# A change to a kernel

A Trainium2 kernel in raw Bass. Each change is traced through the code before it is run; then its result is given, and at the end why.

## The inputs

From the reference program:

~~~python
kernel_name = 'mk_macaron_d2_jaxref_r8_a08d59'
~~~

The reference program's inputs, by name, type and shape:

~~~text
L0_attn_x: float32 [8, 256, 256]
L0_attn_W_in: float32 [1024, 256]
L0_attn_conv_w: float32 [512, 4]
L0_attn_conv_b: float32 [512]
L0_attn_Wx: float32 [160, 512]
L0_attn_dt_ln_w: float32 [128]
L0_attn_b_ln_w: float32 [16]
L0_attn_c_ln_w: float32 [16]
L0_attn_Wdt: float32 [512, 128]
L0_attn_dt_bias: float32 [512]
L0_attn_A: float32 [512, 16]
L0_attn_D: float32 [512]
L0_attn_Wout: float32 [256, 512]
L0_ffn_gate_w: float32 [16, 256]
L0_ffn_w13: float32 [16, 352, 256]
L0_ffn_w2: float32 [16, 256, 176]
L0_ffn_sw13: float32 [704, 256]
L0_ffn_sw2: float32 [256, 352]
L1_attn_Wq: float32 [256, 256]
L1_attn_bq: float32 [256]
L1_attn_Wk: float32 [256, 256]
L1_attn_bk: float32 [256]
L1_attn_Wv: float32 [256, 256]
L1_attn_bv: float32 [256]
L1_attn_Wo: float32 [256, 256]
L1_attn_bo: float32 [256]
L1_ffn_SU_ug: float32 [256]
L1_ffn_SU_dp: float32 [1024]
L1_ffn_Wscale_ug: float32 [2048]
L1_ffn_Wscale_dp: float32 [256]
L1_ffn_W_up: float32 [1024, 256]
L1_ffn_W_gate: float32 [1024, 256]
L1_ffn_W_down: float32 [256, 1024]
~~~

## The kernel

This version passes the check below. Parts that the changes do not touch are left out, as marked.

~~~python
from contextlib import ExitStack
import numpy as np
import concourse.bass as bass
from concourse import mybir
F32 = mybir.dt.float32
F32R = mybir.dt.float32r
ALU = mybir.AluOpType
ACT = mybir.ActivationFunctionType
AX_X = mybir.AxisListType.X
P = 128
BATCH, SEQ, HID = 8, 256, 256
TOK = BATCH * SEQ
TILES = TOK // P
CHUNK = 512
# ... lines 15 to 29 left out
class Sem:
    def __init__(self, k, name, per=0, credit=0, passes=0, total=0):
        self.per, self.key = per, k.kind + name
        key = self.key
        if key in k.used:
            self.sem, self.base = k.used[key]
        else:
            self.sem, self.base = k.ctx.enter_context(k.nc.semaphore(key)), credit
            if credit:
                k.credits.append(self)
        k.used[key] = self.sem, self.base + (total or passes * per)
    def at(self, count, it=0):
        v = it * self.per + (count + self.base)
        assert not isinstance(v, int) or v > 0, (self.key, count, it)
        return v
class Kern:
    def __init__(self, nc, ctx):
        self.nc, self.ctx, self.kind, self.credits, self.used = nc, ctx, "", [], {}
        self.base = 20480
        self.psum = ctx.enter_context(nc.psum_tensor("psum", [P, 8, 512], F32))
        self.X = self.keep("X", [P, TILES, HID])
# ... lines 51 to 61 left out
        self.nm = self.keep("mean_rstd", [P, 2, 2])
# ... lines 63 to 79 left out
    def at(self, name, shape, dt, off):
        return self.nc.alloc_sbuf_tensor_at(name, list(shape), dt, offset=off)
# ... lines 82 to 96 left out
    at = tile * P
# ... lines 98 to 114 left out
class Tail:
# ... lines 116 to 171 left out
    def bank(self, p=1):
# ... lines 173 to 219 left out
    def act(self, e, c, slot):
        k, p = self.k, slot // 2
        if slot in (0, 2) and c < self.by_act:
            e.wait_ge(self.s_rs.sem, self.s_rs.at(p + 1, c))
            for j in range(2):
                m = e.activation(k.xst[:, p, j, :], k.X[:, c * 4 + 2 * p + j, :], ACT.Identity,
                                 bias=k.nm[:, p, j:j + 1], scale=k.rs[:, p, j:j + 1])
# ... lines 227 to 242 left out
        for kb in range(KB):
# ... lines 244 to 271 left out
    def choose(self, e, c, bank, part=None):
# ... lines 273 to 277 left out
        def step(ins, wait=True):
# ... lines 279 to 282 left out
        if part in (None, 0):
            over = red.unsqueeze(2).broadcast_to([P, t, NEXP])
            e.wait_ge(self.r_lg.sem, self.r_lg.at(1, c))
            logits = bank[:, 0:t * NEXP].rearrange("p (j x) -> p j x", j=t)
            step(e.tensor_reduce(red, logits, AX_X, ALU.max))
# ... lines 288 to 306 left out
        step(e.tensor_reduce(all6, lg, AX_X, ALU.add))
        step(e.tensor_scalar(all6, all6, 1e-20, None, ALU.add))
        step(e.reciprocal(inv, all6))
        step(e.tensor_tensor(lg, lg, inv.unsqueeze(2).broadcast_to([P, t, NEXP]), ALU.mult))
        assert n[0] == self.r_v.per, n[0]
    def store_gates(self, e, table, chunks=range(NCH)):
        for c in chunks:
            cols = slice(c * CHUNK, (c + 1) * CHUNK)
            e.wait_ge(self.r_cH.sem, self.r_cH.at(1, c))
            e.dma_start(table[:, cols], self.k.gate[:, cols]).then_inc(self.r_gd[c].sem, 16)
        for c in chunks:
            e.wait_ge(self.r_gd[c].sem, self.r_gd[c].at(16))
    def sync(self, e):
# ... lines 320 to 323 left out
        for p in range(2):
            e.wait_ge(self.s_add.sem, self.s_add.at(p + 1, NCH - 1))
            rows = slice((TILES - 4 + 2 * p) * P, (TILES - 2 + 2 * p) * P)
# ... lines 327 to 329 left out
    def pool(self, e, c, slot):
        if slot in (0, 2) and not self.last:
# ... lines 332 to 336 left out
            if c < self.by_act:
                e.tensor_tensor(k.rs[:, p, :], k.rs[:, p, :], k.half[:, 0:2], ALU.pow).then_inc(self.s_pw.sem, 1)
                e.wait_ge(self.s_pw.sem, self.s_pw.at(2 * p + 1, c))
                e.tensor_tensor(k.nm[:, p, :], k.mv[:, p, :, 0], k.rs[:, p, :], ALU.mult).then_inc(self.s_pw.sem, 1)
                e.wait_ge(self.s_pw.sem, self.s_pw.at(2 * p + 2, c))
                e.tensor_scalar(k.nm[:, p, :], k.nm[:, p, :], -1.0, None, ALU.mult).then_inc(self.s_rs.sem, 1)
# ... lines 343 to 375 left out
    def low(self, e, c, p):
# ... lines 377 to 380 left out
        cols = bass.ds(c * CHUNK + p * 256, 256)
        e.tensor_tensor(k.xL[:, :, cols], self.bank(p).rearrange("p (k t) -> p k t", k=KB),
                        k.xH[:, :, cols].bitcast(F32), ALU.subtract).then_inc(self.s_xL.sem, 1)
    def both(self, e, c, p):
        k, cols = self.k, bass.ds(c * CHUNK + p * 256, 256)
        e.wait_ge(self.s_fw.sem, self.s_fw.at(p + 1, c))
        e.tensor_copy(k.xH[:, :, cols], self.bank(p).rearrange("p (k t) -> p k t", k=KB)).then_inc(self.s_xH.sem, 1)
# ... lines 388 to 398 left out
class Glu:
    WCOLS = 2 * KB * P + HID
    PIECES = 5
# ... lines 402 to 412 left out
    def __init__(self, k, tag, sizes, pack, gates, before, tail, handed=False):
# ... lines 414 to 419 left out
        self.before, self.tail = before, tail
        k.kind = "glu_"
        self.steps = [(g, c, t) for g, n in enumerate(sizes) for c in range(NCH) for t in range(n)]
        self.index = {at: j for j, at in enumerate(self.steps)}
# ... lines 424 to 471 left out
    def used(self, n):
        for g, size in enumerate(self.sizes):
# ... lines 474 to 501 left out
    def piece(self, e, j):
# ... lines 503 to 506 left out
        at, cols = i % self.PIECES, slice(c * CHUNK, (c + 1) * CHUNK)
# ... lines 508 to 513 left out
        for lo, hi, x in cuts:
            row = ones if x is None else table[x, cols]
# ... lines 516 to 543 left out
    def gu(self, e, j):
# ... lines 545 to 552 left out
        cols = slice(c * CHUNK, (c + 1) * CHUNK)
        for half in range(2):
            for kb in range(KB):
                w = slice((half * KB + kb) * P, (half * KB + kb + 1) * P)
                m = three(e, k.psum[:, b + half, :], self.wH[slot][:, w], self.wL[slot][:, w],
                          k.xH[:, kb, cols], k.xL[:, kb, cols], kb == 0, kb == KB - 1)
            m.then_inc((self.s_gu if half else self.s_gs).sem, 1)
    def down(self, e, j):
# ... lines 561 to 564 left out
        w, slot, end = slice(2 * KB * P, 2 * KB * P + HID), self.tile(j) % self.G, t == self.sizes[g] - 1
        for n in range(4):
            rows = slice(n * P, (n + 1) * P)
# ... lines 568 to 754 left out
        t, ps = self.tail, self.k.psum
# ... lines 756 to 779 left out
        t, ps = self.tail, self.k.psum
# ... lines 781 to 821 left out
            t.stats(e, (j + 4) // 2, j % 2)
        for part in range(3):
            if j - part in self.TURN:
                c = self.TURN[j - part]
                t.choose(e, c, self.bank(c), part)
        if j in self.BLOCKS:
            self.prep.sums(e, self.BLOCKS[j])
        if j in self.SCALES:
            self.prep.scales(e, self.SCALES[j])
    def pool(self, e):
        for q in range(self.PAIRS):
            self.tail.pool(e, q // 2, 2 * (q % 2))
class Reentry(Entry):
    BLOCKS = SCALES = {}
    def __init__(self, tail, moe):
        self.k, self.tail, self.moe = tail.k, tail, moe
    def pe(self, e, j):
        t = self.tail
        if j == 0:
            e.wait_ge(t.s_add.sem, t.s_add.at(1, NCH - 1))
        elif j + 2 < self.PAIRS:
            e.wait_ge(t.s_xL.sem, t.s_xL.at(j % 2, (j + 2) // 2))
        if self.LOGITS.get(j) == 0:
            e.wait_ge(t.s_add.sem, t.s_add.at(2, NCH - 1))
        super().pe(e, j)
    def act(self, e, j):
        if j == 0:
            for p in range(2):
                self.tail.act(e, 1, 2 * p)
        super().act(e, j)
class Scan:
    UNITS = 2 * NST
    N = NCH * UNITS
    NBUF = 4
    LAST = {13: ("ln0", 1 - NCH), 19: ("ln1", 1 - NCH)}
    RING = 4
    BOTH = "natural_log_exp_and_others"
    BANK = 7
    ENDS = (7, 4)
    NORM = (RANK, 2 * NST)
    JOBS = {0: ("dt2", 0), 1: ("dt3", 0), 2: ("out0", -1, 0), 3: ("out0", -1, 1), 4: ("v0", 1, 0), 5: ("v0", 1, 1), 6: ("v1", 1, 0),
            7: ("v1", 1, 1), 8: ("h2", 1), 9: ("h3", 1), 10: ("out1", -1, 0), 11: ("out1", -1, 1), 12: ("v2", 1, 0), 13: ("v2", 1, 1),
            14: ("v3", 1, 0), 15: ("v3", 1, 1), 16: ("xp0", 1, 0), 17: ("xp0", 1, 1), 18: ("ms0", 1),
            20: ("dt0", 1), 21: ("dt1", 1), 22: ("xp1", 1, 0), 23: ("xp1", 1, 1), 24: ("ms1", 1),
            25: ("g2", 0), 26: ("g3", 0), 27: ("g0", 1), 29: ("h0", 2), 30: ("h1", 2), 31: ("g1", 1)}
    START = {2: ("h0", 1), 3: ("h1", 1), 10: ("g0", 0), 11: ("g1", 0)}
    DIAG = {0: (0,), 1: (1,), 19: (2, 3)}
    def __init__(self, k, tag, ins, before, tail, table):
        self.k, self.ins, self.before, self.tail, self.table = k, ins, before, tail, table
        k.kind = tag
        self.s_load, self.s_wh, self.s_wl = Sem(k, "load"), Sem(k, "wh"), Sem(k, "wl")
        self.s_one, self.s_zero, self.s_diag = Sem(k, "one"), Sem(k, "zero"), Sem(k, "diag")
        self.s_hin, self.s_hp = Sem(k, "hin"), Sem(k, "hp")
        self.s_cv, self.s_u = Sem(k, "cv"), Sem(k, "u")
        self.s_gin, self.s_sg = Sem(k, "gin"), Sem(k, "sg")
        self.s_xp, self.s_sq, self.s_xw = Sem(k, "xp"), Sem(k, "sq"), Sem(k, "xw")
        self.s_ms, self.s_ln, self.s_rt, self.s_nm = Sem(k, "ms"), Sem(k, "ln"), Sem(k, "rt"), Sem(k, "nm")
        self.s_bH, self.s_bc, self.s_kept = Sem(k, "bH"), Sem(k, "bc"), Sem(k, "kept")
        self.s_B = [Sem(k, f"B{i}") for i in range(self.RING)]
        self.s_dt, self.s_abs, self.s_relu, self.s_e = Sem(k, "dt"), Sem(k, "abs"), Sem(k, "relu"), Sem(k, "e")
        self.s_w, self.s_w1, self.s_l = Sem(k, "w"), Sem(k, "w1"), Sem(k, "l")
        self.s_t, self.s_lost = Sem(k, "t"), Sem(k, "lost")
        self.s_delta, self.s_dtu, self.s_Du = Sem(k, "delta"), Sem(k, "dtu"), Sem(k, "Du")
        self.s_dA, self.s_m, self.s_scan = Sem(k, "dA"), Sem(k, "m"), Sem(k, "scan")
        self.s_C, self.s_z, self.s_y, self.s_yg = Sem(k, "C"), Sem(k, "z"), Sem(k, "y"), Sem(k, "yg")
        self.s_o, self.s_tap, self.s_b0 = Sem(k, "o"), Sem(k, "tap"), Sem(k, "b0")
        self.s_tap0 = Sem(k, "tap0")
        tail.by_act, tail.s_pw = 2, Sem(k, "pw", 4, passes=NCH)
        self.prior, last = {}, ("b0", 0)
        for q in range(self.N):
            it = self.job(q)
            if it and it[2] != 1:
                self.prior[it[0:2]], last = last, it[0:2]
        self.prior["out0", NCH - 1], self.prior["out1", NCH - 1] = last, None
        a = Arena(k, tag)
        new = a.new
        W = KB * 2 * IN
        self.sq = [new(f"squares{i}", [n, CHUNK]) for i, n in enumerate(self.NORM)]
        self.wt = [new(f"weighted{i}", [n, CHUNK]) for i, n in enumerate(self.NORM)]
        self.u01 = new("u01", [P, 2, CHUNK])
        self.u23 = [new("u23", [P, 2, CHUNK])]
        self.ln = new("log", [P, 2, CHUNK])
        self.u23.append(new("u23b", [P, 2, CHUNK]))
        self.sg = new("silu_gate", [P, IB, CHUNK])
        self.delta, self.dtu = new("delta", [P, IB, CHUNK]), new("delta_u", [P, IB, CHUNK])
        self.st = [new(f"state{i}", [P, 2, CHUNK]) for i in range(self.NBUF)]
# ... lines 908 to 910 left out
        at = a.off
# ... lines 912 to 916 left out
        self.hp = new("conv_in", [P, 2, 2, SEQ + KCONV - 1])
# ... lines 918 to 939 left out
    def job(self, q):
        c, r = divmod(q, self.UNITS)
        name, ahead, *half = self.JOBS.get(r, (None, 0))
        if c == NCH - 1 and r in self.LAST:
            name, ahead, *half = self.LAST[r]
        if c == 0 and r in self.START:
            name, ahead, *half = self.START[r]
# ... lines 947 to 984 left out
    def early(self, e):
        e.wait_ge(self.s_load.sem, 16 * self.LOADS)
        w, step = self.raw.shape[1] // 4, self.PACE
        for n in range(4):
            if n % 2 == 0:
                e.wait_ge(self.prev.s_hL.sem, self.prev.s_hL.at(step + 1))
                step += 1
            e.tensor_copy(self.wH[:, n * w:(n + 1) * w], self.raw[:, n * w:(n + 1) * w]).then_inc(self.s_wh.sem, 1)
        e.wait_ge(self.s_wh.sem, self.s_wh.at(4))
        for n in range(4):
            if n % 2 == 0:
                e.wait_ge(self.prev.s_hL.sem, self.prev.s_hL.at(step + 1))
                step += 1
            e.tensor_tensor(self.wL[:, n * w:(n + 1) * w], self.raw[:, n * w:(n + 1) * w],
                            self.wH[:, n * w:(n + 1) * w].bitcast(F32), ALU.subtract).then_inc(self.s_wl.sem, 1)
        e.memset(self.mean[0][:], 1.0 / RANK).then_inc(self.s_one.sem, 1)
        e.memset(self.eps[:], EPS).then_inc(self.s_one.sem, 1)
        e.memset(self.hp[:, :, :, 0:KCONV - 1], 0.0).then_inc(self.s_one.sem, 1)
        for m in range(IB):
            e.wait_ge(self.prev.s_hL.sem, self.prev.s_hL.at(step + 1))
            step += 1
            for tap in range(KCONV):
                e.tensor_scalar(self.taps[:, m, tap, :], self.k.ident[:], self.cw[:, m, tap:tap + 1], None,
                                ALU.mult).then_inc(self.s_diag.sem, 1)
        for m in range(IB):
            e.tensor_scalar(self.Dd[:, m, :], self.k.ident[:], self.D[:, m:m + 1], None,
                            ALU.mult).then_inc(self.s_diag.sem, 1)
    def pool(self, e):
        def inputs(q):
# ... lines 1014 to 1021 left out
            e.tensor_tensor(self.st[q % self.NBUF][:], self.dtu[:, 2 * h:2 * h + 2, :],
                            self.Bs[:, q % self.RING, :].unsqueeze(1).broadcast_to([P, 2, CHUNK]),
# ... lines 1024 to 1059 left out
    def lost(self, e, c, h):
        b, m = 2 * c + h, slice(2 * h, 2 * h + 2)
# ... lines 1062 to 1064 left out
    def step(self, e, c, h):
        b, m = 2 * c + h, slice(2 * h, 2 * h + 2)
# ... lines 1067 to 1069 left out
    def times_u(self, e, c, h):
        b, m = 2 * c + h, slice(2 * h, 2 * h + 2)
# ... lines 1072 to 1080 left out
    def first_steps(self, e):
        m = slice(0, 2)
# ... lines 1083 to 1115 left out
    def tensor(self, e):
        k, ps = self.k, self.k.psum
        def project(c, m, bank):
            cols = slice(c * CHUNK, (c + 1) * CHUNK)
            self.before.ready(e, c)
            for kb in range(KB):
                w = slice(kb * 2 * IN + m * P, kb * 2 * IN + (m + 1) * P)
                x = three(e, ps[:, bank, :], self.wH[:, w], self.wL[:, w], k.xH[:, kb, cols], k.xL[:, kb, cols],
                          kb == 0, kb == KB - 1)
            return x
        def conv(c, m, bank, part):
            e.wait_ge(self.s_hp.sem, self.s_hp.at(4 * c + m + 1))
            for tap in range(2 * part, 2 * part + 2):
                x = e.matmul(ps[:, bank, :].rearrange("p (s t) -> p s t", s=2), self.taps[:, m, tap, :],
                             self.hp[:, m % 2, :, tap:tap + SEQ], start=(tap == 0), stop=(tap == KCONV - 1))
# ... lines 1131 to 1148 left out
        def output(c, p, bank, part):
            e.wait_ge(self.s_yg.sem, self.s_yg.at(2 * c + 2))
            for j in range(2) if part is None else (part,):
                rows = slice((2 * p + j) * P, (2 * p + j + 1) * P)
# ... lines 1153 to 1179 left out
        def begin():
# ... lines 1181 to 1186 left out
            for ib in range(IB):
                e.wait_ge(self.s_u.sem, self.s_u.at(ib + 1))
                for i, (a, n) in enumerate(((0, RANK), (RANK, 2 * NST))):
# ... lines 1190 to 1202 left out
            e.matmul(ps[:, self.BANK, :], self.pick[:, 0:1].broadcast_to([P, P]), self.bc[:, 0, :], start=True,
                     stop=True).then_inc(self.s_b0.sem, 1)
            e.wait_ge(self.s_relu.sem, self.s_relu.at(2))
        def spread(q):
# ... lines 1207 to 1210 left out
            e.matmul(ps[:, 6, :], self.pick[:, x:x + 1].broadcast_to([P, P]), self.bc[:, c % 2, :], start=True,
# ... lines 1212 to 1234 left out
        for i, bank in enumerate(self.ENDS):
# ... lines 1236 to 1238 left out
    def scalar(self, e):
        k, ps = self.k, self.k.psum
# ... lines 1241 to 1243 left out
        def first_tap(i):
            e.wait_ge(self.s_hp.sem, self.s_hp.at(i + 1))
            e.activation(self.u(0, i).rearrange("p (s t) -> p s t", s=2), self.hp[:, i % 2, :, 0:SEQ], ACT.Copy,
# ... lines 1247 to 1342 left out
        for it, bank in ((("h0", 0), 0), (("h1", 0), 1), (("v0", 0), None), (("h2", 0), 2), (("v1", 0), None),
# ... lines 1344 to 1376 left out
    def vector(self, e):
        k, ps = self.k, self.k.psum
        def convolve(i):
# ... lines 1380 to 1382 left out
            for tap in range(1, KCONV):
                x, w = self.hp[:, i % 2, :, tap:tap + SEQ], self.cw[:, i, tap:tap + 1]
# ... lines 1385 to 1394 left out
        def weigh(q):
# ... lines 1396 to 1398 left out
            e.tensor_tensor(st[:], st[:], ps[:, 6, :].unsqueeze(1).broadcast_to([P, 2, CHUNK]), ALU.mult).then_inc(self.s_z.sem, 1)
        def gate(c, h):
            b, m = 2 * c + h, slice(2 * h, 2 * h + 2)
# ... lines 1402 to 1406 left out
        def add(c, p, bank=self.BANK):
# ... lines 1408 to 1418 left out
        for b in range(2):
            e.tensor_copy(self.bc[64:P, b, :], self.eye[64:P, 0:1].broadcast_to([64, CHUNK]))
# ... lines 1421 to 1437 left out
        e.tensor_tensor(self.st[0][:], self.dtu[:, 0:2, :], ps[:, self.BANK, :].unsqueeze(1).broadcast_to([P, 2, CHUNK]),
                        ALU.mult).then_inc(self.s_m.sem, 1)
        for q in range(self.N):
            c, r = divmod(q, self.UNITS)
            scan(q)
            if c and r in (5, 13):
                add(c - 1, 0 if r == 5 else 1)
            if c == NCH - 1 and r in (15, 21):
                low(0, r // 21)
            weigh(q)
            if q and r % NST == 0:
                gate((q - 1) // self.UNITS, 0 if r else 1)
            if c == NCH - 1 and r in (5, 13):
                self.tail.stats(e, 0, int(r == 13))
        gate(NCH - 1, 1)
        for p in range(2):
            self.tail.stats(e, 1, p)
        for p in range(2):
            add(NCH - 1, p, self.ENDS[p])
        if not self.next:
            self.tail.final(self.tail.dve, e)
class Attention:
    UNITS = 8
    N = NCH * UNITS
    ROWS = 3 * HD + 2
    PAIRS = HEADS // 2
    JOBS = {(0, 1): ("v1", 0), (1, 1): ("q0", 1), (2, 0): ("ln0", -1), (2, 1): ("k0", 1), (3, 1): ("out1", -1),
            (4, 1): ("q1", 1), (5, 1): ("k1", 1), (6, 0): ("ln1", -1), (6, 1): ("v0", 1), (7, 1): ("out0", 0)}
    BANK, NORM = 7, 5
    def __init__(self, k, tag, ins, before, tail, rows, fixed):
        self.k, self.ins, self.before, self.tail = k, ins, before, tail
        self.rows, self.fixed = rows, fixed
        k.kind = tag
        self.s_load, self.s_wh, self.s_wl = Sem(k, "load"), Sem(k, "wh"), Sem(k, "wl")
        self.s_fix, self.s_kept, self.s_fill = Sem(k, "fix"), Sem(k, "kept"), Sem(k, "fill")
        self.s_one, self.s_bo = Sem(k, "one"), Sem(k, "bo")
        self.s_in, self.s_hi, self.s_lo = Sem(k, "in"), Sem(k, "hi"), Sem(k, "lo")
        self.s_row = [Sem(k, f"row{i}") for i in range(2)]
        self.s_stack = [[Sem(k, f"stack{i}_{kb}") for kb in range(KB)] for i in range(2)]
        self.s_SA, self.s_S, self.s_nA, self.s_nB = Sem(k, "SA"), Sem(k, "S"), Sem(k, "nA"), Sem(k, "nB")
        self.s_left = Sem(k, "left")
        self.s_eA, self.s_exp, self.s_rec = Sem(k, "eA"), Sem(k, "exp"), Sem(k, "rec")
        self.s_p, self.s_T = Sem(k, "p"), Sem(k, "T")
        self.s_pt01, self.s_pt2, self.s_pv = Sem(k, "pt01"), Sem(k, "pt2"), Sem(k, "pv")
        self.s_vp, self.s_v = Sem(k, "vp"), Sem(k, "v")
        self.s_oH, self.s_oL, self.s_out = Sem(k, "oH"), Sem(k, "oL"), Sem(k, "out")
        self.prior, last = {}, ("v1", 0)
        for c in range(NCH):
            for u in range(self.UNITS):
                for slot in range(2):
                    job = self.job(c, u, slot)
                    if job and job[0][0:2] != "ln":
                        self.prior[job], last = last, job
        self.prior["out1", NCH - 1] = last
        a = Arena(k, tag)
        new = a.new
        self.pt = new("pT", [P, 2, 3, CHUNK])
        self.p0, self.p1 = new("p0", [P, 3, 4, P]), new("p1", [P, 3, 4, SEQ])
        self.v = new("v", [P, 4, self.PAIRS, 3 * HD])
        assert a.off <= k.arena + Glu.FFN_LOW
        a.off = k.arena + Glu.FFN_LOW
        self.st = [new(f"stack{i}", [P, KB, 4, CHUNK], F32R) for i in range(2)]
        W = KB * HID
        self.wH, self.wL = new("w_hi", [P, 4 * W], F32R), new("w_lo", [P, 4 * W], F32R)
        assert a.off <= Glu.early_at(k)
        a.off = Glu.ffn_raw_at(k)
        self.raw, self.mraw = new("w_raw", [P, 4 * W]), new("mask_raw", [P, P])
        assert a.off <= k.nc.sbuf_usable_end
        own = Arena(k, tag)
        own.off = k.gate_at
        new = own.new
        self.mask, self.one = new("mask", [P, P], F32R), new("ident_r", [P, P], F32R)
        self.bo = new("bo", [P, HID])
        self.bq, self.bk, self.bv = new("bq", [P, KB]), new("bk", [P, KB]), new("bv", [P, KB])
        self.bqs = new("bq_scaled", [P, KB])
        self.nm = new("neg_max", [P, 3, 8])
        self.sum, self.rec = new("p_sum", [P, 3, 8]), new("recip", [P, 3, 8])
        assert own.off <= k.gate_at + 4 * TOK
        acc = Arena(k, tag)
        acc.off = k.acc_at
        self.fix = [acc.new(n, [64, CHUNK], t) for n, t in (("fix", F32), ("fix_hi", F32R), ("fix_lo", F32R))]
# ... lines 1519 to 1522 left out
    def job(self, c, u, slot):
        name, ahead = self.JOBS.get((u, slot), (None, 0))
        if not name or name == "v1" and c == 0 or name == "out1" and c == 0 or c + ahead >= NCH:
# ... lines 1526 to 1531 left out
    def head(self, y, g):
        half, x = y // 2, 2 * g + y % 2
        return slice(64 * half, 64 * half + self.ROWS), x
    def weight(self, which, kb):
        at = (which * KB + kb) * HID
# ... lines 1537 to 1544 left out
        tail, c = self.norm_of(c)
        tail.home = self.k.psum[:, self.NORM, :]
        {"pe": tail.pe, "both": tail.both}[part](e, c, slot)
        tail.home = None
    def load(self, e):
        i = self.ins
        for n, w in enumerate(("Wq", "Wk", "Wv", "Wo")):
            e.dma_start(self.raw[:, n * KB * HID:(n + 1) * KB * HID], i[w]).then_inc(self.s_load.sem, 16)
        for dst, name in ((self.mraw, "mask"), (self.bq, "bq"), (self.bk, "bk"), (self.bv, "bv"), (self.fix[0], "fixed")):
            e.dma_start(dst[:], i[name]).then_inc(self.s_load.sem, 16)
        e.dma_start(self.bo[:], i["bo"].partition_broadcast(P)).then_inc(self.s_load.sem, 16)
    def sync(self, e):
        self.prev.prev.freed(e)
        e.wait_ge(self.prev.s_wH.sem, self.prev.s_wH.at(FFN_TILES))
        e.wait_ge(self.prev.s_wL.sem, self.prev.s_wL.at(FFN_TILES))
        self.load(e)
        e.wait_ge(self.s_fix.sem, self.s_fix.at(2))
        for i in range(2):
            e.dma_start(self.fixed[i], self.fix[1 + i][:].bitcast(F32)).then_inc(self.s_kept.sem, 16)
        e.wait_ge(self.s_kept.sem, self.s_kept.at(32))
        for kb in range(KB):
            for half in range(2):
                r = 64 * half + 3 * HD
                e.dma_start(self.st[0][r:r + 2, kb, :, :].bitcast(F32),
                            self.fixed[0][32:34, :].unsqueeze(1).broadcast_to([2, 4, CHUNK])
                            ).then_inc(self.s_fill.sem, 16)
                for i in range(2):
                    rows = self.fixed[i][8 * kb:8 * kb + 8, :].rearrange("(m two) t -> two m t", two=2)
                    e.dma_start(self.st[1][r + i:r + i + 1, kb, :, :].bitcast(F32),
                                rows[half:half + 1, :, :]).then_inc(self.s_fill.sem, 16)
        for c in range(NCH):
            for kb in range(KB):
                n = KB * c + kb
                for i in range(2):
                    e.wait_ge(self.s_lo.sem, self.s_lo.at(2 * n + i + 1))
                    for part, tile in enumerate((self.stH, self.stL)):
                        e.dma_start(self.rows[part, i, c, kb * P:(kb + 1) * P, :],
                                    tile[:, i, :].bitcast(F32)).then_inc(self.s_row[i].sem, 16)
                for i in range(2):
                    e.wait_ge(self.s_row[i].sem, self.s_row[i].at(32 * (n + 1)))
                    if c and i == 0:
                        e.wait_ge(self.s_S.sem, self.s_S.at(8 * (c - 1) + 4 * kb + 4))
                    for part, r in zip(((0, 1, 0), (0, 0, 1))[i], (0, HD, 2 * HD)):
                        src = self.rows[part, i, c, kb * P:(kb + 1) * P, :].rearrange("(m h d) t -> h d m t", h=2, d=HD)
                        for half in range(2):
                            at = 64 * half + r
                            e.dma_start(self.st[i][at:at + HD, kb, :, :].bitcast(F32), src[half]).then_inc(self.s_stack[i][kb].sem, 16)
        if self.tail.last:
            self.tail.sync(e)
    def pool(self, e):
        def bias(c):
            e.wait_ge(self.before.s_xs.sem, self.before.s_xs.at(2, c))
            x = self.k.X[:, 4 * c:4 * c + 4, :]
            e.tensor_tensor(x, x, self.bo[:].unsqueeze(1).broadcast_to([P, 4, HID]), ALU.add).then_inc(self.s_bo.sem, 1)
        def divide(n):
            e.wait_ge(self.s_rec.sem, self.s_rec.at(n + 1))
            r = n % 3
            for at, p, w in ((0, self.p0[:, r, :, :], P), (4, self.p1[:, r, :, :], SEQ)):
                m = e.tensor_tensor(p, p, self.rec[:, r, at:at + 4].unsqueeze(2).broadcast_to([P, 4, w]), ALU.mult)
            m.then_inc(self.s_p.sem, 1)
        e.wait_ge(self.s_load.sem, self.s_load.at(16 * self.LOADS))
        for c in range(NCH - 1):
            bias(c)
        self.prev.freed(e)
        e.memset(self.v[:], 0.0).then_inc(self.s_one.sem, 1)
        divide(0)
        for n in range(self.N):
            c, u = divmod(n, self.UNITS)
            if n + 1 < self.N:
                divide(n + 1)
            if u in (0, 4):
                tail, tc = self.norm_of(c - 1)
                tail.pool(e, tc, u // 2)
            if c == 0 and u == 6:
                bias(NCH - 1)
    def vacant(self, e, job):
        name, c = self.prior[job]
        n = int(name[-1])
        if name in ("q0", "k0", "q1", "k1"):
            e.wait_ge(self.s_lo.sem, self.s_lo.at(self.block(name, c) + 1))
        elif name in ("v0", "v1"):
            e.wait_ge(self.s_v.sem, self.s_v.at(2 * c + n + 1))
        else:
# ... lines 1628 to 1631 left out
    def project(self, e, name, c, bank):
        k, which, kb = self.k, "qk".index(name[0]), int(name[1])
        cols = slice(c * CHUNK, (c + 1) * CHUNK)
        self.before.ready(e, c)
        for b in range(KB):
            wH, wL = (w[:, kb * P:(kb + 1) * P] for w in self.weight(which, b))
            m = three(e, k.psum[:, bank, :], wH, wL, k.xH[:, b, cols], k.xL[:, b, cols], b == 0, b == KB - 1)
# ... lines 1639 to 1647 left out
    def tensor(self, e):
        k, ps = self.k, self.k.psum
        def values(c, p, bank):
            self.before.ready(e, c)
            for j in range(2):
                cols = slice(c * CHUNK + (2 * p + j) * P, c * CHUNK + (2 * p + j + 1) * P)
                for b in range(KB):
                    m = three(e, ps[:, bank, j * HID:(j + 1) * HID], k.xH[:, b, cols], k.xL[:, b, cols],
                              *self.weight(2, b), j == 0 and b == 0, j == 1 and b == KB - 1)
            m.then_inc(self.s_vp.sem, 1)
        def output(c, p):
            e.wait_ge(self.s_oL.sem, self.s_oL.at(4 * c + p + 3))
            for j in range(2):
                cols = slice((2 * p + j) * P, (2 * p + j + 1) * P)
                for b in range(KB):
                    m = three(e, ps[:, self.BANK, j * HID:(j + 1) * HID], self.oH[:, b, cols], self.oL[:, b, cols],
                              *self.weight(3, b), j == 0 and b == 0, j == 1 and b == KB - 1)
            m.then_inc(self.s_out.sem, 1)
        def job(c, u, slot):
            it = self.job(c, u, slot)
            if not it:
                return
            self.vacant(e, it)
            name, c = it
            n = int(name[-1])
            if name[0] in "qk":
                self.project(e, name, c, self.BANK)
            elif name[0] == "v":
                values(c, n, self.BANK)
            else:
                output(c, n)
        def norm(c, u, n):
            it = self.job(c, u, 0)
            if it:
                e.wait_ge(self.s_pt2.sem, self.s_pt2.at(n))
                self.guest("pe", e, it[1], 2 * int(it[0][-1]) + 1)
            return it
        def scores(n):
            c, kb, b, g = self.unit(n)
            if n % 4 == 0:
                for i in range(2):
                    e.wait_ge(self.s_stack[i][kb].sem, self.s_stack[i][kb].at(96 * (c + 1)))
            if n:
                e.wait_ge(self.s_eA.sem, self.s_eA.at(n))
            q, kk = self.st
            def early(y):
                r, x = self.head(y, g)
                return e.matmul(ps[:, 0, y * P:(y + 1) * P], q[r, kb, x, b * SEQ:b * SEQ + P],
                                kk[r, kb, x, b * SEQ:b * SEQ + P], start=False, stop=(y == 3))
            def late(y):
                r, x = self.head(y, g)
                return e.matmul(ps[:, 1 + y // 2, y % 2 * SEQ:(y % 2 + 1) * SEQ], q[r, kb, x, b * SEQ + P:(b + 1) * SEQ],
                                kk[r, kb, x, b * SEQ:(b + 1) * SEQ], start=(y % 2 == 0), stop=False)
            def masked():
                e.matmul(ps[:, 0, :].rearrange("p (x t) -> p x t", x=4), self.one[:],
                         self.mask[:].unsqueeze(1).broadcast_to([P, 4, P]), start=True, stop=False)
            masked()
            if n:
                e.wait_ge(self.s_exp.sem, self.s_exp.at(n))
            early(0)
            late(2)
            early(1).then_inc(self.s_left.sem, 1)
            late(3)
            late(0)
            e.wait_ge(self.s_left.sem, self.s_left.at(n + 1))
            early(2)
            late(1)
            early(3).then_inc(self.s_SA.sem, 1)
            for y in range(2):
                m = e.matmul(ps[:, 1 + y, :].rearrange("p (x t) -> p x t", x=2)[:, :, P:], self.one[:],
                             self.mask[:].unsqueeze(1).broadcast_to([P, 2, P]), start=False, stop=True)
            m.then_inc(self.s_S.sem, 1)
        def turn(n, groups, norm):
            e.wait_ge(self.s_p.sem, self.s_p.at(n + 1))
            if norm and 2 in groups:
                tail, tc = self.norm_of(norm[1])
                e.wait_ge(tail.s_xL.sem, tail.s_xL.at(int(norm[0][-1]) + 1, tc))
            for t in groups:
                if n and t < 2:
                    e.wait_ge(self.s_pt01.sem, self.s_pt01.at(2 * n - 1 + t))
                elif n:
                    e.wait_ge(self.s_pt2.sem, self.s_pt2.at(n))
                for x in range(4):
                    if t == 2:
                        block = self.p1[:, n % 3, x, P:]
                    elif x % 2:
                        block = self.p1[:, n % 3, 2 * t + x // 2, 0:P]
                    else:
                        block = self.p0[:, n % 3, 2 * t + x // 2, :]
                    m = e.transpose(ps[:, 3 + t, x * P:(x + 1) * P], block, k.ident[:])
                m.then_inc(self.s_T.sem, 1)
        def weigh(n):
            c, kb, b, g = self.unit(n)
            e.wait_ge(self.s_v.sem, self.s_v.at(2 * c + b + 1))
            if n > 1 and g == 0:
                e.wait_ge(self.s_oL.sem, self.s_oL.at(n // 2))
            for t in range(2):
                for x in range(4):
                    if t == 0 and x % 2 == 0:
                        e.wait_ge(self.s_pt01.sem, self.s_pt01.at(2 * n + x // 2 + 1))
                    elif x == 0:
                        e.wait_ge(self.s_pt2.sem, self.s_pt2.at(n + 1))
                    v = self.v[:, 2 * b + t, 4 * kb + x, g * HD:(g + 2) * HD]
                    at = 32 * x
                    if t == 0:
                        m = e.matmul(ps[at:at + 32, 6, 0:SEQ], v, self.pt[:, n % 2, x // 2, x % 2 * SEQ:(x % 2 + 1) * SEQ],
                                     start=(g == 0), stop=False)
                    else:
                        m = e.matmul(ps[at:at + 32, 6, P:SEQ], v, self.pt[:, n % 2, 2, x * P:(x + 1) * P],
                                     start=False, stop=(g == 1))
            m.then_inc(self.s_pv.sem, 1)
        e.wait_ge(self.s_fill.sem, self.s_fill.at(16 * 6 * KB))
# ... lines 1760 to 1796 left out
    def beside_dve(self, e, j):
        W = KB * HID
        if j == 13:
            e.wait_ge(self.s_load.sem, self.s_load.at(16 * self.LOADS))
            e.tensor_scalar(self.bqs[:], self.bq[:], HD ** -0.5, None, ALU.mult)
            e.tensor_copy(self.mask[:], self.mraw[:])
            e.tensor_copy(self.one[:], self.k.ident[:])
# ... lines 1804 to 1818 left out
        n, i, kb = self.block(name, c), "qk".index(name[0]), int(name[1])
        e.wait_ge(self.s_in.sem, self.s_in.at(n + 1))
        if n >= 2:
            e.wait_ge(self.s_row[i].sem, self.s_row[i].at(32 * (n // 2)))
        bias = (self.bqs, self.bk)[i]
        e.activation(self.stH[:, i, :], self.k.psum[:, bank, :], ACT.Identity,
                     bias=bias[:, kb:kb + 1]).then_inc(self.s_hi.sem, 1)
    def rows_lo(self, e, name, c, bank):
        n, i, kb = self.block(name, c), "qk".index(name[0]), int(name[1])
        e.wait_ge(self.s_hi.sem, self.s_hi.at(n + 1))
        bias = (self.bqs, self.bk)[i]
        e.scalar_tensor_tensor(self.stL[:, i, :], self.k.psum[:, bank, :], bias[:, kb:kb + 1],
                               self.stH[:, i, :].bitcast(F32), ALU.add, ALU.subtract).then_inc(self.s_lo.sem, 1)
    def scalar(self, e):
        k, ps = self.k, self.k.psum
        def values_out(c, p, bank):
            e.wait_ge(self.s_vp.sem, self.s_vp.at(2 * c + p + 1))
            if c:
                e.wait_ge(self.s_pv.sem, self.s_pv.at(8 * c - 2 + 2 * p))
            else:
                e.wait_ge(self.s_one.sem, self.s_one.at(1))
            v = self.v[:, 2 * p:2 * p + 2, :, :].rearrange("p a m (z d) -> p (a m) z d", d=HD)[:, :, 0:3:2, :]
            e.activation(v, ps[:, bank, :].rearrange("p (a z d) -> p a z d", z=2, d=HD), ACT.Copy).then_inc(self.s_v.sem, 1)
        def out_hi(m):
            c, kb, b, _ = self.unit(2 * m + 1)
            e.wait_ge(self.s_pv.sem, self.s_pv.at(2 * m + 2))
            if c:
                e.wait_ge(self.s_out.sem, self.s_out.at(2 * c - 1 + b))
            e.activation(self.oH[:, kb, b * SEQ:(b + 1) * SEQ], ps[:, 6, 0:SEQ], ACT.Identity,
                         bias=self.bv[:, kb:kb + 1]).then_inc(self.s_oH.sem, 1)
        def job(c, u, slot):
            it = self.job(c, u, slot)
            if not it:
                return
            name, c = it
            n = int(name[-1])
            if name[0] in "qk":
                self.rows_hi(e, name, c, self.BANK)
            elif name[0] == "v":
                values_out(c, n, self.BANK)
        def exps(n, part):
            if part == 0:
                e.wait_ge(self.s_nA.sem, self.s_nA.at(n + 1))
                if n >= 3:
                    e.wait_ge(self.s_T.sem, self.s_T.at(3 * n - 6))
                    e.wait_ge(self.s_rec.sem, self.s_rec.at(n - 2))
                for x in range(4):
                    m = e.activation(self.p0[:, n % 3, x, :], ps[:, 0, x * P:(x + 1) * P], ACT.Exp,
                                     bias=self.nm[:, n % 3, x:x + 1], accum_out=self.sum[:, n % 3, x:x + 1])
                m.then_inc(self.s_eA.sem, 1)
                return
            e.wait_ge(self.s_nB.sem, self.s_nB.at(n + 1))
            for x in range(4):
                m = e.activation(self.p1[:, n % 3, x, :], ps[:, 1 + x // 2, x % 2 * SEQ:(x % 2 + 1) * SEQ], ACT.Exp,
                                 bias=self.nm[:, n % 3, 4 + x:5 + x], accum_out=self.sum[:, n % 3, 4 + x:5 + x])
            m.then_inc(self.s_exp.sem, 1)
        def keep(n, t):
            e.wait_ge(self.s_T.sem, self.s_T.at(3 * n + t + 1))
            if n > 1:
                e.wait_ge(self.s_pv.sem, self.s_pv.at(n - 1))
            e.activation(self.pt[:, n % 2, t, :], ps[:, 3 + t, :], ACT.Copy).then_inc(self.s_pt01.sem, 1)
        self.prev.freed(e)
        exps(0, 0)
        exps(0, 1)
        self.rows_hi(e, "q1", 0, 3)
        self.rows_hi(e, "k1", 0, 4)
        exps(1, 0)
        exps(1, 1)
        values_out(0, 0, 5)
        values_out(0, 1, self.BANK)
        for n in range(self.N):
            c, u = divmod(n, self.UNITS)
            if n + 2 < self.N:
                exps(n + 2, 0)
                exps(n + 2, 1)
            if n == self.N - 2:
                self.next.early_hi(e, 0)
                keep(n, 0)
                keep(n, 1)
            if n and n % 2 == 0:
                out_hi(n // 2 - 1)
            job(c, u, 1)
            if n != self.N - 2:
                keep(n, 0)
                keep(n, 1)
        self.next.early_hi(e, 1)
        out_hi(self.N // 2 - 1)
    def vector(self, e):
        k, ps = self.k, self.k.psum
        def out_lo(m):
            c, kb, b, _ = self.unit(2 * m + 1)
            e.wait_ge(self.s_oH.sem, self.s_oH.at(m + 1))
            at = slice(b * SEQ, (b + 1) * SEQ)
            e.scalar_tensor_tensor(self.oL[:, kb, at], ps[:, 6, 0:SEQ], self.bv[:, kb:kb + 1],
                                   self.oH[:, kb, at].bitcast(F32), ALU.add, ALU.subtract).then_inc(self.s_oL.sem, 1)
        def add(c, p):
            e.wait_ge(self.s_out.sem, self.s_out.at(2 * c + p + 1))
            e.wait_ge(self.s_bo.sem, self.s_bo.at(c + 1))
            x = k.X[:, 4 * c + 2 * p:4 * c + 2 * p + 2, :].rearrange("p j f -> p (j f)")
            e.tensor_tensor(x, x, ps[:, self.BANK, :], ALU.add).then_inc(self.tail.s_add.sem, 1)
        def job(c, u, slot):
            it = self.job(c, u, slot)
            if not it:
                return
            name, c = it
            n = int(name[-1])
            if name[0] in "qk":
                self.rows_lo(e, name, c, self.BANK)
            elif name[0:3] == "out":
                add(c, n)
            elif name[0:2] == "ln":
                self.guest("both", e, c, n)
        def first(n):
            e.wait_ge(self.s_SA.sem, self.s_SA.at(n + 1))
            e.tensor_reduce(self.nm[:, n % 3, 0:4], ps[:, 0, :].rearrange("p (x t) -> p x t", x=4), AX_X,
                            ALU.max, negate=True).then_inc(self.s_nA.sem, 1)
        def second(n):
            e.wait_ge(self.s_S.sem, self.s_S.at(n + 1))
            e.tensor_reduce(self.nm[:, n % 3, 4:8], ps[:, 1:3, :].rearrange("p b (x t) -> p (b x) t", x=2), AX_X,
                            ALU.max, negate=True).then_inc(self.s_nB.sem, 1)
        def recip(n):
            e.wait_ge(self.s_exp.sem, self.s_exp.at(n + 1))
            if n >= 3:
                e.wait_ge(self.s_p.sem, self.s_p.at(n - 2))
            e.reciprocal(self.rec[:, n % 3, :], self.sum[:, n % 3, :]).then_inc(self.s_rec.sem, 1)
        def keep(n):
            e.wait_ge(self.s_T.sem, self.s_T.at(3 * n + 3))
            if n > 1:
                e.wait_ge(self.s_pv.sem, self.s_pv.at(n - 1))
            e.tensor_copy(self.pt[:, n % 2, 2, :], ps[:, 5, :]).then_inc(self.s_pt2.sem, 1)
        def norm(c, u):
            tail, tc = self.norm_of(c - 1)
            if u in (0, 4):
                tail.stats(e, tc, u // 4)
            if u in (1, 5):
                tail.norm(e, tc, u // 4)
        first(0)
        second(0)
        self.rows_lo(e, "q1", 0, 3)
        self.rows_lo(e, "k1", 0, 4)
        first(1)
        second(1)
        recip(0)
        for n in range(self.N):
            c, u = divmod(n, self.UNITS)
            if n + 1 < self.N:
                recip(n + 1)
            if n + 2 < self.N:
                first(n + 2)
            if n + 2 < self.N:
                second(n + 2)
            norm(c, u)
            job(c, u, 0)
            keep(n)
            if n and n % 2 == 0:
                out_lo(n // 2 - 1)
            job(c, u, 1)
            if n == self.N - 2:
                self.next.early_lo(e, 0)
        self.next.early_lo(e, 1)
        out_lo(self.N // 2 - 1)
        add(NCH - 1, 1)
class Prep:
# ... lines 1982 to 2051 left out
    def sums(self, e, n):
# ... lines 2053 to 2062 left out
        for kb, op in enumerate((ALU.add, ALU.subtract)):
# ... lines 2064 to 2066 left out
        for kb in range(KB):
# ... lines 2068 to 2071 left out
    def pool(self, e):
        step = self.PACE
        e.wait_ge(self.s_ev.sem, self.s_ev.at(self.NB + 2))
        for stage, h in enumerate((1, 2, 4)):
# ... lines 2076 to 2080 left out
            for to, op in enumerate((ALU.add, ALU.subtract)):
                e.wait_ge(self.moe.s_hL.sem, self.moe.s_hL.at(step + 1))
                step += 1
                for x in range(2):
                    rows, cols = (slice(x * n, (x + 1) * n), slice(0, f)) if h < 4 else (slice(0, 1), slice(x * f, (x + 1) * f))
                    e.tensor_tensor(b[:, rows, to, cols], a[:, rows, 0, cols], a[:, rows, 1, cols],
# ... lines 2087 to 2095 left out
        for t in range(0, FFN_TILES, 2):
# ... lines 2097 to 2099 left out
            e.tensor_tensor(self.d[1][:, t:t + 2, :], self.d[1][:, t:t + 2, :],
                            self.cd[:].unsqueeze(1).broadcast_to([P, 2, HID]), ALU.mult).then_inc(self.s_d.sem, 1)
def program(nc, ins, out, stages=6):
    with ExitStack() as ctx:
# ... lines 2104 to 2109 left out
        rows = nc.dram_tensor("attn_rows", [2, 2, NCH, HID, CHUNK], F32, kind="Internal").ap()
# ... lines 2111 to 2161 left out
        def _(e):
# ... lines 2163 to 2166 left out
            parts[1].early(e)
# ... lines 2168 to 2190 left out
def layout(inputs):
# ... lines 2192 to 2233 left out
    fixed[:HEADS] = np.tile(-slopes[:, None] * (SEQ - 1 - np.arange(SEQ, dtype=f32))[None, :], (1, 2))
    fixed[32:] = 1.0
    out["fixed"] = fixed
    out["mask"] = np.where(np.arange(P)[None, :] > np.arange(P)[:, None], MASKED, 0.0).astype(f32)
# ... lines 2238 to 2248 left out
def kernel(**inputs):
# ... lines 2250 to 2255 left out
    out = nc.dram_tensor("out", [BATCH, SEQ, HID], F32, kind="ExternalOutput").ap()
    program(nc, ins, out)
    return run_bass_kernel_spmd(nc, [arrays], core_ids=[0]).results[0]["out"]
~~~

## The check

Each version is built for the chip and then run in the instruction-level simulator with its race detector on. The run must end, and the outputs must be finite and agree with the reference within bounds. A version can fail by a data race, a semaphore race, a deadlock, NaN or inf, wrong values, a read of memory that it has not written, or a refusal by the build. The simulator fills memory that was never written with NaN and refuses most reads of bytes that still belong to an earlier tile.

## Change 1, to the kernel above

~~~diff
--- before.py
+++ after.py
@@ -1475,7 +1475,6 @@
         self.s_row = [Sem(k, f"row{i}") for i in range(2)]
         self.s_stack = [[Sem(k, f"stack{i}_{kb}") for kb in range(KB)] for i in range(2)]
         self.s_SA, self.s_S, self.s_nA, self.s_nB = Sem(k, "SA"), Sem(k, "S"), Sem(k, "nA"), Sem(k, "nB")
-        self.s_left = Sem(k, "left")
         self.s_eA, self.s_exp, self.s_rec = Sem(k, "eA"), Sem(k, "exp"), Sem(k, "rec")
         self.s_p, self.s_T = Sem(k, "p"), Sem(k, "T")
         self.s_pt01, self.s_pt2, self.s_pv = Sem(k, "pt01"), Sem(k, "pt2"), Sem(k, "pv")
@@ -1583,7 +1582,7 @@
                 for i in range(2):
                     e.wait_ge(self.s_row[i].sem, self.s_row[i].at(32 * (n + 1)))
                     if c and i == 0:
-                        e.wait_ge(self.s_S.sem, self.s_S.at(8 * (c - 1) + 4 * kb + 4))
+                        e.wait_ge(self.s_S.sem, self.s_S.at(16 * (c - 1) + 8 * kb + 8))
                     for part, r in zip(((0, 1, 0), (0, 0, 1))[i], (0, HD, 2 * HD)):
                         src = self.rows[part, i, c, kb * P:(kb + 1) * P, :].rearrange("(m h d) t -> h d m t", h=2, d=HD)
                         for half in range(2):
@@ -1693,30 +1692,29 @@
             def early(y):
                 r, x = self.head(y, g)
                 return e.matmul(ps[:, 0, y * P:(y + 1) * P], q[r, kb, x, b * SEQ:b * SEQ + P],
-                                kk[r, kb, x, b * SEQ:b * SEQ + P], start=False, stop=(y == 3))
+                                kk[r, kb, x, b * SEQ:b * SEQ + P], start=False, stop=(y % 2 == 1))
             def late(y):
                 r, x = self.head(y, g)
                 return e.matmul(ps[:, 1 + y // 2, y % 2 * SEQ:(y % 2 + 1) * SEQ], q[r, kb, x, b * SEQ + P:(b + 1) * SEQ],
                                 kk[r, kb, x, b * SEQ:(b + 1) * SEQ], start=(y % 2 == 0), stop=False)
-            def masked():
-                e.matmul(ps[:, 0, :].rearrange("p (x t) -> p x t", x=4), self.one[:],
-                         self.mask[:].unsqueeze(1).broadcast_to([P, 4, P]), start=True, stop=False)
-            masked()
+            def masked(bank, cols, start):
+                return e.matmul(ps[:, bank, :].rearrange("p (x t) -> p x t", t=P)[:, cols, :], self.one[:],
+                                self.mask[:].unsqueeze(1).broadcast_to([P, 2, P]), start=start, stop=not start)
+            masked(0, slice(2, 4), True)
             if n:
                 e.wait_ge(self.s_exp.sem, self.s_exp.at(n))
+            early(2)
+            late(0)
+            early(3).then_inc(self.s_SA.sem, 1)
+            late(1)
+            masked(1, slice(1, 4, 2), False).then_inc(self.s_S.sem, 1)
+            e.wait_ge(self.s_SA.sem, self.s_SA.at(2 * n + 1))
+            masked(0, slice(0, 2), True)
             early(0)
             late(2)
-            early(1).then_inc(self.s_left.sem, 1)
+            early(1).then_inc(self.s_SA.sem, 1)
             late(3)
-            late(0)
-            e.wait_ge(self.s_left.sem, self.s_left.at(n + 1))
-            early(2)
-            late(1)
-            early(3).then_inc(self.s_SA.sem, 1)
-            for y in range(2):
-                m = e.matmul(ps[:, 1 + y, :].rearrange("p (x t) -> p x t", x=2)[:, :, P:], self.one[:],
-                             self.mask[:].unsqueeze(1).broadcast_to([P, 2, P]), start=False, stop=True)
-            m.then_inc(self.s_S.sem, 1)
+            masked(2, slice(1, 4, 2), False).then_inc(self.s_S.sem, 1)
         def turn(n, groups, norm):
             e.wait_ge(self.s_p.sem, self.s_p.at(n + 1))
             if norm and 2 in groups:
@@ -1858,17 +1856,19 @@
                 values_out(c, n, self.BANK)
         def exps(n, part):
             if part == 0:
-                e.wait_ge(self.s_nA.sem, self.s_nA.at(n + 1))
                 if n >= 3:
                     e.wait_ge(self.s_T.sem, self.s_T.at(3 * n - 6))
                     e.wait_ge(self.s_rec.sem, self.s_rec.at(n - 2))
-                for x in range(4):
+                for x in (2, 3, 0, 1):
+                    if x % 2 == 0:
+                        e.wait_ge(self.s_nA.sem, self.s_nA.at(2 * n + (1 if x else 2)))
                     m = e.activation(self.p0[:, n % 3, x, :], ps[:, 0, x * P:(x + 1) * P], ACT.Exp,
                                      bias=self.nm[:, n % 3, x:x + 1], accum_out=self.sum[:, n % 3, x:x + 1])
                 m.then_inc(self.s_eA.sem, 1)
                 return
-            e.wait_ge(self.s_nB.sem, self.s_nB.at(n + 1))
             for x in range(4):
+                if x % 2 == 0:
+                    e.wait_ge(self.s_nB.sem, self.s_nB.at(2 * n + x // 2 + 1))
                 m = e.activation(self.p1[:, n % 3, x, :], ps[:, 1 + x // 2, x % 2 * SEQ:(x % 2 + 1) * SEQ], ACT.Exp,
                                  bias=self.nm[:, n % 3, 4 + x:5 + x], accum_out=self.sum[:, n % 3, 4 + x:5 + x])
             m.then_inc(self.s_exp.sem, 1)
@@ -1929,13 +1929,15 @@
             elif name[0:2] == "ln":
                 self.guest("both", e, c, n)
         def first(n):
-            e.wait_ge(self.s_SA.sem, self.s_SA.at(n + 1))
-            e.tensor_reduce(self.nm[:, n % 3, 0:4], ps[:, 0, :].rearrange("p (x t) -> p x t", x=4), AX_X,
-                            ALU.max, negate=True).then_inc(self.s_nA.sem, 1)
+            for i, x in enumerate((2, 0)):
+                e.wait_ge(self.s_SA.sem, self.s_SA.at(2 * n + i + 1))
+                e.tensor_reduce(self.nm[:, n % 3, x:x + 2], ps[:, 0, x * P:(x + 2) * P].rearrange("p (x t) -> p x t", x=2),
+                                AX_X, ALU.max, negate=True).then_inc(self.s_nA.sem, 1)
         def second(n):
-            e.wait_ge(self.s_S.sem, self.s_S.at(n + 1))
-            e.tensor_reduce(self.nm[:, n % 3, 4:8], ps[:, 1:3, :].rearrange("p b (x t) -> p (b x) t", x=2), AX_X,
-                            ALU.max, negate=True).then_inc(self.s_nB.sem, 1)
+            for i in range(2):
+                e.wait_ge(self.s_S.sem, self.s_S.at(2 * n + i + 1))
+                e.tensor_reduce(self.nm[:, n % 3, 4 + 2 * i:6 + 2 * i], ps[:, 1 + i, :].rearrange("p (x t) -> p x t", x=2),
+                                AX_X, ALU.max, negate=True).then_inc(self.s_nB.sem, 1)
         def recip(n):
             e.wait_ge(self.s_exp.sem, self.s_exp.at(n + 1))
             if n >= 3:
~~~

### Trace

1. Hunks in order.
- `s_left` is removed.
- Sync: the `s_S` threshold before refilling `self.st[0]` becomes 16(c-1)+8kb+8.
- `scores(n)`: bank 0 is filled in two halves, columns 256:512 and then 0:256, each with its own `start=True` mask matmul. Banks 1 and 2 get their masks separately. `s_SA` and `s_S` each rise by two per unit.
- `exps(n, 0)`: block order 2, 3, 0, 1, with waits on `s_nA` at 2n+1 and 2n+2. `exps(n, 1)`: waits on `s_nB` at 2n+1 and 2n+2.
- `first` and `second` on the Vector engine: two reductions each, with one increment per half.

2. Removed semaphore. The printed users of `s_left` were `early(1).then_inc(self.s_left.sem, 1)` and `wait_ge(self.s_left.sem, ...)`, and both go. Its job was to separate heads 0/1 (`head` gives rows starting at 0) from heads 2/3 (rows starting at 64) when they write bank 0. In the new order `early(2)` and `early(3)` come first, then `e.wait_ge(self.s_SA.sem, self.s_SA.at(2 * n + 1))`, and only then `early(0)` and `early(1)`. The increment sits on `early(3)` itself, so the row-64 writes are complete before any row-0 write to bank 0. The two row tiles stay apart. `late(0)` and `late(1)` write bank 1 from rows 0. `late(2)` and `late(3)` write bank 2 from rows 64. No bank is shared between row tiles in flight there.

3. Counts by hand. For n=0, `s_SA` reaches 1 (after early(3)) and 2 (after early(1)), and `s_S` reaches 1 (bank 1) and 2 (bank 2). For n=9, the values are 19 and 20. For n=31 (N = NCH*8 with TOK/CHUNK = 4 chunks), they are 63 and 64. `first(n)` waits 2n+1 then 2n+2, and `second(n)` the same on `s_S`. `s_nA` and `s_nB` rise by two per unit, and `exps` waits 2n+1 for blocks 2, 3 (`1 if x else 2` with x=2) and 2n+2 for blocks 0, 1. All agree. Only PE increments `s_SA` and `s_S` in the printed lines, and matmuls complete in program order, so each threshold names one instruction.

4. Sync threshold. For c=1, kb=0 the wait is 8: units n=0..3 give 8 increments of `s_S`. For kb=1 it is 16, after n=7. For c=3, kb=1 it is 32+8+8=48, after n=23. The last increment of a unit is on `masked(2, ...)`, issued after `late(3)` and after all the `early` reads, so the old stacks have been read. This closes.

5. Mask shapes and accumulation. Viewing a bank as four blocks of 128, `slice(2, 4)` is columns 256:512, `slice(0, 2)` is 0:256, and `slice(1, 4, 2)` is blocks 1 and 3, the same columns as the old `[:, :, P:]`. The operand count is 2 by 128 on both sides. In bank 0 the second `start=True` clears the written bits of the whole 2 KiB bank but not data. Does anything accumulate later on columns 256:512? `early(2)` and `early(3)` are already complete, so their sums stand. `early(0)` and `early(1)` find the bits set by `masked(0, slice(0, 2), True)` and add. In bank 1 `late(0)` starts, `late(1)` finds clear bits and overwrites, and the mask then adds. Bank 2 is alike. The values would be right.

6. Who else touches bank 0 while its second half is being filled? After `early(3)` makes `s_SA` equal 2n+1, the Vector engine passes `self.s_SA.at(2 * n + i + 1)` with i=0 and reads `ps[:, 0, 256:512]` in `tensor_reduce`. The same value releases the PE wait, and PE then writes bank 0, columns 0:256, with `masked(0, slice(0, 2), True)`, `early(0)` and `early(1)`. For n=0: value 1 releases both. PE does not wait on `s_nA` anywhere in `scores`. The next wait of PE related to this bank is `s_eA.at(n)` at the start of the following unit, which is too late. In the other direction the reduction waits only for 2n+1, not 2n+2. So the read and the three writes are unordered.

7. Does the disjointness of columns help? The output of each is all 128 partitions, so every quadrant of bank 0 is in both. The Trainium skill's PSUM page states that a TensorE write and a VectorE read on one bank and quadrant collide even at disjoint columns, that the hardware does not arbitrate, and that the guard must be by bank and quadrant, not address. A column split is no guard. The fault recurs at every n, for example n=9, where value 19 releases both.

8. ScalarE on bank 0. `exps(n, 0)` with x=2 waits only for `s_nA` 2n+1, then reads columns 256:384 and 384:512. Nothing orders this with PE's `early(0)` and `early(1)`, nor with the Vector engine's second reduction of columns 0:256, which waits `s_SA` 2n+2. That gives a ScalarE read against a PE write and against a VectorE read in the same bank. The same page counts reads against reads as collisions too. In the old version `s_SA` came after the last `early`, `s_nA` after the one reduction, and `s_eA` before the next `masked()`, so bank 0 passed strictly from engine to engine.

9. Banks 1 and 2. `s_S` 2n+1 comes after the last write to bank 1, and PE goes on to banks 0 and 2 only. The Vector engine reads bank 1 then bank 2, each after its own increment. ScalarE reads bank 1 after `s_nB` 2n+1 while the Vector engine may read bank 2, which is another bank. The next unit's `late(0)` follows `s_exp.at(n)`. These are clean.

10. Other order questions. `m.then_inc(self.s_eA.sem, 1)` now sits on x=1, the last in ScalarE order; the queue is FIFO and all of bank 0 is then read. `self.nm[:, n % 3, ...]` is rewritten three units later, after `recip(n - 1)` on the same queue waited for `s_exp`, so the old readers are done. Is there a cycle? PE's only new wait is on its own earlier `early(3)`, so none appears. Lines 1760 to 1796, the rest of the PE loop, are left out, and nothing is assumed of them; no call order there can put a wait inside `scores`.

11. Weighing. Numbers, counts and progress hold. The bank 0 overlap of steps 6 and 8 is unordered on every unit, starting at n=0, and the check counts an unordered PSUM bank conflict as a race. The first to be met should be the first reduction in `first(0)` against PE's second mask or `early(0)`. The residual doubt is whether the detector works per bank or per byte. The forecast is a data race.

Verdict before the run: it fails with a data race (chance of passing: 10 in 100).

### Result

The version failed with a data race.

~~~text
PsumBankConflict: PSUM bank conflict (core 0): PE WRITE(psum) and the earlier DVE READ(psum) both use PSUM bank 0, partitions 0-31, and nothing orders them: the earlier instruction is DVE instruction #1523 and engine PE is only synchronized with DVE instructions through #1520.
Prior Instruction I-6586 : DVE TensorReduce wait:S[attn_SA]>=1 out=[dt.float32@attn_neg_max_190_set+2:[[24, 128], [1, 2]]] in=[dt.float32@psum_set+256:[[4096, 128], [128, 2], [1, 128]]] op=AluOpType.max axis=AxisListType.X negate=True  update:S[attn_nA]++1
Current Instruction I-18450 :  PE Matmult wait:S[attn_SA]>=1 out=[dt.float32@psum_set:[[4096, 128], [1, 256]]] in=[dt.float32r@attn_mask_183_set:[[128, 128], [0, 2], [1, 128]], dt.float32r@attn_ident_r_184_set:[[128, 128], [1, 128]]] start_tensor_calc=True stop_tensor_calc=False tile_size=(128, 128) tile_position=(0, 0) 
~~~

## Trying a fix

Steps 6 and 7 found this: DVE #1523, I-6586, reads columns 256:512 of bank 0; PE I-18450 is the second mask; both pass `attn_SA>=1`. Step 8's ScalarE reads need the same cure. Later reader waits suffice; a PE wait on `s_nA` rests on left-out call order.

~~~diff
--- before.py
+++ after.py
@@ -1860,7 +1860,6 @@
                     e.wait_ge(self.s_T.sem, self.s_T.at(3 * n - 6))
                     e.wait_ge(self.s_rec.sem, self.s_rec.at(n - 2))
+                e.wait_ge(self.s_nA.sem, self.s_nA.at(2 * n + 2))
                 for x in (2, 3, 0, 1):
-                    if x % 2 == 0:
-                        e.wait_ge(self.s_nA.sem, self.s_nA.at(2 * n + (1 if x else 2)))
                     m = e.activation(self.p0[:, n % 3, x, :], ps[:, 0, x * P:(x + 1) * P], ACT.Exp,
                                      bias=self.nm[:, n % 3, x:x + 1], accum_out=self.sum[:, n % 3, x:x + 1])
@@ -1930,6 +1929,6 @@
                 self.guest("both", e, c, n)
         def first(n):
-            for i, x in enumerate((2, 0)):
-                e.wait_ge(self.s_SA.sem, self.s_SA.at(2 * n + i + 1))
+            e.wait_ge(self.s_SA.sem, self.s_SA.at(2 * n + 2))
+            for x in (2, 0):
                 e.tensor_reduce(self.nm[:, n % 3, x:x + 2], ps[:, 0, x * P:(x + 2) * P].rearrange("p (x t) -> p x t", x=2),
                                 AX_X, ALU.max, negate=True).then_inc(self.s_nA.sem, 1)
~~~

Bank 0 now passes whole from PE to DVE at `s_SA` 2n+2, to ScalarE at `s_nA` 2n+2, and back at `s_eA`. Counts stay two per unit, and PE gains no wait, so no new cycle appears. The split masks, the reversed order and the per-bank reductions remain. A left-out user of the doubled counts, or a second fault in banks 1 and 2, is the remaining risk; a pass is likely. Chance of passing: 88 in 100.

The patched version passed the check.

By the printed lines bank 0 is now handed over whole between engines, and the pass agrees with that, so the patch cures the fault; it was not run on a chip. The Vector engine gives up its early reduction of columns 256:512 and ScalarE its early exponentials in bank 0; the early handover of bank 1 stays. The ScalarE hunk, for step 8's overlap, was not tested alone, and no run reported that overlap.

## Why change 1 failed

The rule is in the Trainium skill's PSUM page: accesses of two engines are kept apart by bank and quadrant, so an order is needed even between disjoint columns. Before the change one `s_SA` increment after the last `early` supplied it. A run on a chip would go wrong where the two overlap in time: the page measured a TensorE write with a VectorE read at disjoint columns as a collision error, with mostly wrong data read. A chip was not run.

The trace in hindsight. Steps 6 and 7 decided it and hold. One detail of step 6 is off by one: the unit after n waits `self.s_eA.at(n + 1)`, and the `s_exp` wait named in step 9 is likewise `self.s_exp.at(n + 1)`; neither touches the verdict. In step 10, the call that protects slot `n % 3` of `self.nm` before unit n + 3 rewrites it is `recip(n + 2)`, not `recip(n - 1)`; the conclusion there stands. The doubt left in step 11, whether the detector works per bank or per byte, is settled: it reported columns that do not overlap.

Step 8's further fault, ScalarE reading bank 0 beside PE writes and the second reduction, was not reported. By the code the patched version lacks it, because ScalarE waits for the second increment of `s_nA`, which follows both reductions. Step 10 left the hidden part of the PE loop open, and the verdict did not rest on it.

To carry over. When a PSUM bank is split into column halves so that a reader can start early, check that every other engine's next access to that bank and quadrant, a read as well as a write, is ordered with that reader's access. A signal that only releases both orders neither, and disjoint columns of one bank and quadrant can still collide.
